# A change to a kernel

A Trainium2 kernel in raw Bass. Each change is traced through the code before it is run; then its result is given, and at the end why.

## The kernel

This version passes the check below. Lines that stand in the diff are not repeated here, as marked.

~~~python
from contextlib import ExitStack
import concourse.bass as bass
import numpy as np
from concourse import mybir
ALU = mybir.AluOpType
ACT = mybir.ActivationFunctionType
F32 = mybir.dt.float32
F32R = mybir.dt.float32r
I32 = mybir.dt.int32
P = 128
FIELDS, DIM = 40, 64
DUOS = FIELDS // 2
BLOCK = 512
SUB = BLOCK // P
# ... lines 15 to 27 stand in the diff
FIRST_TILE = {i: min(t for t, (f, _) in enumerate(TILES) if f == i) for i in range(FIELDS - 1)}
LAST_TILE = {i: max(t for t, (f, _) in enumerate(TILES) if f == i) for i in range(FIELDS - 1)}
def pair_index(i, j):
    return i * (2 * FIELDS - i - 1) // 2 + j - i - 1
def z_place(t):
    k, r = divmod(t, 64)
    strips = 4 if k < ZK - 1 else 3
    return k, r % strips, 2 * (r // strips)
def duo_tiles_before(n):
    return n * n
def w1_rows(n_dense):
    rows = np.zeros((P, ZK), np.int32)
    for t, (i, m) in enumerate(TILES):
        k, strip, r = z_place(t)
        for par in range(2):
            j = 2 * m + par
            if j > i:
                rows[32 * strip + r + par, k] = pair_index(i, j)
    n_pairs = FIELDS * (FIELDS - 1) // 2
    rows[DENSE_ROW:DENSE_ROW + n_dense, ZK - 1] = n_pairs + np.arange(n_dense)
    return rows
def chunk_segments(c):
    out, t = [], CHUNK * c
    while t < CHUNK * (c + 1):
        i = TILES[t][0]
        n = min(LAST_TILE[i] + 1, CHUNK * (c + 1)) - t
        m_low = TILES[t + n - 1][1]
        out.append((t - CHUNK * c, i, m_low, n))
        t += n
    return out
def weight_place(t):
    c = t // CHUNK
    for pos, i, m_low, n in chunk_segments(c):
        if TILES[t][0] == i:
            return c % W_SLOTS, pos + TILES[t][1] - m_low
    raise AssertionError
# ... lines 64 to 102 stand in the diff
    H1, H2 = W_top2.shape
# ... lines 104 to 116 stand in the diff
        def sb(name, shape, dt=F32):
            return ctx.enter_context(nc.sbuf_tensor(name, shape, dt))
        def psum(name, shape):
# ... lines 120 to 130 stand in the diff
        raw_or_h1 = sb("raw_or_h1", [P, 4, BLOCK])
        prod = sb("prod", [P, PROD_SLOTS, 2, BLOCK])
        z_sb = sb("z_sb", [P, ZK, BLOCK])
        h2_sb = sb("h2_sb", [P, M2, BLOCK])
        y_row = sb("y_row", [P, BLOCK])
        w1_sb = sb("w1_sb", [P, ZK, H1])
        w2_sb = sb("w2_sb", [P, M1, H2])
        w3_sb = sb("w3_sb", [P, M2])
        b1_sb = sb("b1_sb", [P, M1])
        b2_sb = sb("b2_sb", [P, M2])
        ident = sb("ident", [P, P])
        ones_both = sb("ones_both", [P, 62])
        ones_odd = sb("ones_odd", [P, 62])
        dense_all = sb("dense_all", [P, NS, N_DENSE])
        dense_blk = sb("dense_blk", [P, SUB, N_DENSE])
        ids_all = sb("ids_all", [P, NS, FIELDS], I32)
        ids_blk = [sb(f"ids_blk{h}", [P, SUB, FIELDS // 2], I32) for h in range(2)]
        w1_ids = sb("w1_ids", [P, ZK], I32)
        raw = raw_or_h1[0:DIM].rearrange("p a b -> p (a b)").rearrange("p (s c) -> p s c", s=2)
        h1_sb = raw_or_h1
        w_split = nc.dram_tensor("w_split", (CHUNKS, P, CHUNK * P), F32, kind="Internal").ap()
        ids_in = sem("ids_in")
        w1_ids_in = sem("w1_ids_in")
        dense_in = sem("dense_in")
        mlp_in = sem("mlp_in")
        w1_in = sem("w1_in")
        rows_in = [sem(f"rows_in{m}") for m in range(DUOS)]
        raw_in = [sem(f"raw_in{s}") for s in range(2)]
        w_in = [sem(f"w_in{s}") for s in range(W_SLOTS)]
        w_out = [sem(f"w_out{s}") for s in range(W_SLOTS)]
        ids_copied = sem("ids_copied")
        rows_free = sem("rows_free")
        ident_zero = sem("ident_zero")
        ident_done = sem("ident_done")
        ones_zero = sem("ones_zero")
        ones_done = sem("ones_done")
        whi_done = sem("whi_done")
        wlo_done = sem("wlo_done")
# ... lines 169 to 174 stand in the diff
        prods_done = sem("prods_done")
        sums_done = sem("sums_done")
        z_read = sem("z_read")
        y_done = sem("y_done")
        y_out = sem("y_out")
        block = ctx.enter_context(nc.Block())
        @block.sync
        def _(sp):
            sp.dma_start(ids_all[:], ids.rearrange("(s p) f -> p s f", p=P)).then_inc(ids_in, 16)
            def load_raw(c):
                for pos, i, m_low, n in chunk_segments(c):
                    dst = raw[:, c % 2, pos * P:(pos + n) * P].rearrange("d (q e) -> d q e", e=DIM)
                    first, skip = 2 * m_low, 0
                    if first == i == 0:
                        sp.dma_start(dst[:, 0], W_pair[0]).then_inc(raw_in[c % 2], 16)
                        first, skip = 1, 1
                    lo = pair_index(i, first)
                    sp.dma_start(dst[:, skip:], W_pair[lo:lo + 2 * n - skip].rearrange(
                        "q d e -> d q e")).then_inc(raw_in[c % 2], 16)
            for c in range(CHUNKS + 1):
                if c < CHUNKS:
                    if c >= 2:
                        sp.wait_ge(wlo_done, c - 1)
                    load_raw(c)
                if c == 1:
                    sp.dma_start(w2_sb[:], W_top2.rearrange("(k p) n -> p k n", p=P)).then_inc(mlp_in, 16)
                    sp.dma_start(w3_sb[:], W_top3.rearrange("(k p) o -> p (k o)", p=P), allow_slow_non_contiguous=True).then_inc(mlp_in, 16)
                    sp.dma_start(b1_sb[:], b_top1.rearrange("(m p) -> p m", p=P), allow_slow_non_contiguous=True).then_inc(mlp_in, 16)
                    sp.dma_start(b2_sb[:], b_top2.rearrange("(m p) -> p m", p=P), allow_slow_non_contiguous=True).then_inc(mlp_in, 16)
                    sp.dma_start(w1_ids[:], w1_row_ids).then_inc(w1_ids_in, 16)
                    sp.dma_start(dense_all[:], dense_ctx.rearrange("(s p) f -> p s f", p=P)).then_inc(dense_in, 16)
                if c >= 1:
                    sp.wait_ge(wlo_done, c)
                    sp.dma_start(w_split[c - 1], w_ring[:, (c - 1) % W_SLOTS, :].bitcast(F32)).then_inc(
                        w_out[(c - 1) % W_SLOTS], 16)
            for s in range(W_SLOTS):
                sp.wait_ge(w_out[s], 16 * (CHUNKS // W_SLOTS))
            with sp.Fori(1, NB) as b:
                for c in range(CHUNKS):
                    freed = NT * b + CHUNK * (c + 1 - W_SLOTS)
                    sp.wait_ge(mains_done, freed)
                    sp.dma_start(w_ring[:, c % W_SLOTS, :].bitcast(F32), w_split[c]).then_inc(
                        w_in[c % W_SLOTS], 16)
        @block.gpsimd
        def _(pool):
            nc.gpsimd.memset(ident[:], 0.0).then_inc(ident_zero, 1)
            pool.wait_ge(ident_zero, 1)
            nc.gpsimd.affine_select(out=ident[:], in_=ident[:], compare_op=ALU.not_equal, fill=1.0,
                                    base=0, pattern=[[-1, P]], channel_multiplier=1).then_inc(ident_done, 1)
            def copy_ids(b, half):
                nc.gpsimd.tensor_copy(
                    ids_blk[half][:],
# ... lines 227 to 312 stand in the diff
                            pe.wait_ge(wlo_done, c + 1)
# ... lines 314 to 343 stand in the diff
            def mlp(b, ev, use):
                bank = turn_bank(b, use)
# ... lines 346 to 368 stand in the diff
                bank = turn_bank(b, use)
                pe.wait_ge(dense_copied, b + 1)
                for s in range(SUB):
                    op = pe.transpose(bank[0:N_DENSE, s * P:(s + 1) * P], dense_blk[:, s, :], ident[:])
                op.then_inc(turned, 1)
# ... lines 374 to 397 stand in the diff
            nc.vector.memset(z_sb[DENSE_ROW:P, ZK - 1, :], 0.0).then_inc(ones_zero, 1)
            nc.vector.memset(ones_odd[:], 0.0).then_inc(ones_zero, 1)
            dve.wait_ge(ones_zero, 2)
            nc.vector.memset(ones_both[0:DIM, 30:31], 1.0)
            nc.vector.memset(ones_both[DIM:P, 31:32], 1.0)
            nc.vector.memset(ones_odd[DIM:P, 31:32], 1.0).then_inc(ones_done, 1)
            def weight_low(c):
                dve.wait_ge(whi_done, c + 1)
                slot = w_ring[:, c % W_SLOTS, :]
                nc.vector.tensor_tensor(slot[DIM:P], raw[:, c % 2, :], slot[0:DIM].bitcast(F32),
                                        ALU.subtract).then_inc(wlo_done, 1)
# ... lines 409 to 426 stand in the diff
                else:
                    nc.vector.tensor_tensor(prod[:, q % PROD_SLOTS, 0], u_ps[:, bank, :], x_exact[:, n0, :], ALU.mult)
                    op = nc.vector.tensor_tensor(prod[:, q % PROD_SLOTS, 1], u_ps[:, bank + 1, :],
                                                 x_exact[:, n1, :], ALU.mult)
                op.then_inc(prods_done, 1)
            for q in range(PAIRS2):
                products(0, q, uses_first)
            with dve.Fori(1, NB) as b:
                for q in range(PAIRS2):
                    products(b, q, uses_later)
        @block.scalar
        def _(act):
            def weight_high(c):
                act.wait_ge(raw_in[c % 2], 16 * RAW_DMAS[c])
                if c >= W_SLOTS:
# ... lines 442 to 506 stand in the diff
                    act.wait_ge(y_out, 16 * b)
                nc.scalar.copy(z_sb[DENSE_ROW:DENSE_ROW + N_DENSE, ZK - 1, :], bank[0:N_DENSE]).then_inc(turn_read, 1)
            def copy_dense(b):
                if not isinstance(b, int):
# ... lines 511 to 532 stand in the diff
                        mlp(b, ev, uses[ev])
            for c in WEIGHTS_AT[0]:
                weight_high(c)
            act.wait_ge(dense_in, 16)
            act.wait_ge(mlp_in, 64)
            act.wait_ge(ones_zero, 2)
            run_block(0, order_first, uses_first)
# ... lines 540 to 558 stand in the diff
    nc = bacc.Bacc("TRN2", target_bir_lowering=False, num_devices=1)
    arrays = {}
    def dram(name, a):
        arrays[name] = np.ascontiguousarray(a)
        return nc.dram_tensor(name, a.shape, mybir.dt.from_np(arrays[name].dtype), kind="ExternalInput").ap()
    args = {k: dram("in_" + k, np.asarray(v)) for k, v in inputs.items()}
    tables = [args[f"tbl_{f}"] for f in range(FIELDS)]
    rows = dram("w1_row_ids", w1_rows(args["dense_ctx"].shape[1]))
    out = nc.dram_tensor("out_y", (args["dense_ctx"].shape[0], 1), F32, kind="ExternalOutput").ap()
    dlrm_tower(nc, args["dense_ctx"], args["ids"], tables, args["W_top1"], args["b_top1"], args["W_top2"],
               args["b_top2"], args["W_top3"], args["L0_rec_W"], rows, out)
    r = run_bass_kernel_spmd(nc, [arrays], core_ids=[0])
    return r.results[0]["out_y"]
~~~

## The check

Each version is built for the chip and then run in the instruction-level simulator with its race detector on. The run must end, and the outputs must be finite and agree with the reference within bounds. A version can fail by a data race, a semaphore race, a deadlock, NaN or inf, wrong values, a read of memory that it has not written, or a refusal by the build. The simulator fills memory that was never written with NaN and refuses most reads of bytes that still belong to an earlier tile.

## Change 1, to the kernel above

~~~diff
--- before.py
+++ after.py
@@ -15,13 +15,17 @@
 CHUNK = 8
 W_SLOTS = 5
 STACK_DUOS = 3
-PROD_SLOTS = 4
-LOOK = 3
+U_SLOTS = 3
+PROD_SLOTS = 8
+AHEAD = 13
+LOOK = 2
 TILES = [(i, m) for i in range(FIELDS - 2, -1, -1) for m in range(DUOS - 1, (i + 1) // 2 - 1, -1)]
 NT = len(TILES)
-GROUPS = NT // 4
+GROUP = 8
+GROUPS = NT // GROUP
 PAIRS2 = NT // 2
 CHUNKS = NT // CHUNK
+K_GROUPS = 64 // GROUP
 ZK = -(-NT // 64)
 Z_LAST = NT - 64 * (ZK - 1)
 DENSE_ROW = 96
@@ -64,39 +68,35 @@
 def order_of_block(with_mlp):
     duo_at = {}
     for n in range(DUOS):
-        g = duo_tiles_before(n) // 4 - LOOK
+        g = duo_tiles_before(n) // GROUP - LOOK
         if n >= STACK_DUOS:
-            g = max(g, (duo_tiles_before(n - STACK_DUOS + 1) - 1) // 4 + 1)
-        duo_at.setdefault(max(g, 0), []).append(("duo", n))
-    mlp_at = {0: [("l1", 0)], 1: [("l1", 1)], 2: [("l1", 2)], 3: [("l1", 3)],
-              5: [("l2", 0)], 6: [("l2", 1)], 8: [("l3", 0)], 9: [("l3", 1)]}
+            g = max(g, (duo_tiles_before(n - STACK_DUOS + 1) - 1) // GROUP + 1)
+        assert g <= duo_tiles_before(n) // GROUP
+        duo_at.setdefault(max(g, 0), []).append(n)
+    mlp_at = {0: ("l1", 0), 1: ("l1", 1), 2: ("l1", 2), 3: ("l1", 3), 4: ("l2", 0), 5: ("l2", 1), 7: ("l3", 0)}
     out = []
     for g in range(GROUPS):
-        out += duo_at.get(g, [])
+        duos = duo_at.get(g, [])
+        for k, n in enumerate(duos):
+            out.append(("duo", n))
+            if k:
+                out.append(("stack", n - 1))
+        if duos:
+            out.append(("stack", duos[-1]))
         out.append(("main", g))
         if g:
             out.append(("sum", g - 1))
-        if with_mlp:
-            out += mlp_at.get(g, [])
-        if g == GROUPS - 8:
-            out.append(("dense",))
+        if with_mlp and g in mlp_at:
+            out.append(mlp_at[g])
+        if g == GROUPS - 4:
+            out.append(("dense", 0))
     return out + [("sum", GROUPS - 1)]
 def fields_of(n):
     m = DUOS - 1 - n
     return [f for f in (2 * m + 1, 2 * m) if f < FIELDS - 1]
 def turn_uses(order):
-    uses, u = {}, 0
-    for ev in order:
-        if ev[0] == "duo":
-            uses[("T", ev[1])] = u
-            u += 1
-            for f in fields_of(ev[1]):
-                uses[("E", f)] = u
-                u += 1
-        elif ev[0] in ("l1", "l2", "l3", "dense"):
-            uses[ev] = u
-            u += 1
-    return uses, u
+    events = [ev for ev in order if ev[0] in ("duo", "l1", "l2", "l3", "dense")]
+    return {ev: u for u, ev in enumerate(events)}
 def dlrm_tower(nc, dense_ctx, ids, tables, W_top1, b_top1, W_top2, b_top2, W_top3, W_pair,
                w1_row_ids, out):
     BATCH, N_DENSE = dense_ctx.shape
@@ -104,13 +104,12 @@
     M1, M2 = H1 // P, H2 // P
     NB = BATCH // BLOCK
     NS = BATCH // P
-    assert M1 == 4 and M2 == 2 and GROUPS * 4 == NT and CHUNKS * CHUNK == NT
+    assert M1 == 4 and M2 == 2 and GROUPS * GROUP == NT and CHUNKS * CHUNK == NT
     order_first = order_of_block(False)
     order_later = order_of_block(True)
-    uses_first, n_first = turn_uses(order_first)
-    uses_later, n_later = turn_uses(order_later)
-    assert all(n_first - uses_first["E", f] == n_later - uses_later["E", f] for f in range(6))
-    assert n_later % 2 == 0
+    uses_first, uses_later = turn_uses(order_first), turn_uses(order_later)
+    uses_last = {ev: u for u, ev in enumerate(LAST_MLP)}
+    n_first, n_later = len(uses_first), len(uses_later)
     def turns_before(b):
         return 0 if isinstance(b, int) and b == 0 else b * n_later + (n_first - n_later)
     with ExitStack() as ctx:
@@ -120,11 +119,10 @@
             return ctx.enter_context(nc.psum_tensor(name, shape, F32))
         def sem(name):
             return ctx.enter_context(nc.semaphore(name))
-        u_ps = psum("u_ps", [P, 4, BLOCK])
-        z_ps = psum("z_ps", [P, 2, BLOCK])
-        turn_ps = psum("turn_ps", [P, 2, BLOCK])
+        u_ps = psum("u_ps", [P, 2 * U_SLOTS, BLOCK])
+        z_ps = psum("z_ps", [P, BLOCK])
+        turn_ps = psum("turn_ps", [P, BLOCK])
         rows = sb("rows", [P, DUOS, SUB, P])
-        halves = sb("halves", [P, STACK_DUOS, SUB, 2, 2 * DIM])
         x_exact = sb("x_exact", [P, DUOS, BLOCK])
         x_stack = sb("x_stack", [P, 2 * STACK_DUOS, 2, BLOCK], F32R)
         w_ring = sb("w_ring", [P, W_SLOTS, CHUNK * P], F32R)
@@ -169,6 +167,7 @@
         hi_done = sem("hi_done")
         lo_done = sem("lo_done")
         dense_copied = sem("dense_copied")
+        stack_done = sem("stack_done")
         turned = sem("turned")
         turn_read = sem("turn_read")
         mains_done = sem("mains_done")
@@ -227,86 +226,88 @@
                     ids_all[:, bass.ds(b * SUB, SUB), (1 - half) * FIELDS // 2:(2 - half) * FIELDS // 2],
                 ).then_inc(ids_copied, 1)
                 pool.wait_ge(ids_copied, 2 * b + half + 1)
-            def gather(n):
+            def gather(n, par):
                 m = DUOS - 1 - n
                 half = n // (DUOS // 2)
-                for par in (1, 0):
-                    f = 2 * m + par
-                    for s in range(SUB):
-                        at = f - (1 - half) * FIELDS // 2
-                        nc.gpsimd.indirect_dma_start(
-                            rows[:, m, s, par * DIM:(par + 1) * DIM], None, tables[f],
-                            bass.IndirectOffsetOnAxis(ap=ids_blk[half][:, s, at:at + 1], axis=0),
-                        ).then_inc(rows_in[m], 16)
+                f = 2 * m + par
+                at = f - (1 - half) * FIELDS // 2
+                for s in range(SUB):
+                    nc.gpsimd.indirect_dma_start(
+                        rows[:, m, s, par * DIM:(par + 1) * DIM], None, tables[f],
+                        bass.IndirectOffsetOnAxis(ap=ids_blk[half][:, s, at:at + 1], axis=0),
+                    ).then_inc(rows_in[m], 16)
             def low_half(b, n):
-                m = DUOS - 1 - n
-                slot = halves[:, n % STACK_DUOS]
                 pool.wait_ge(hi_done, DUOS * b + n + 1)
-                nc.gpsimd.tensor_tensor(
-                    slot[:, :, :, DIM:2 * DIM], rows[:, m].rearrange("p s (h d) -> p s h d", h=2),
-                    slot[:, :, :, 0:DIM], ALU.subtract).then_inc(lo_done, 1)
+                for f in fields_of(n):
+                    at, (hi, lo) = (slice(0, DIM), (0, 1)) if f % 2 == 0 else (slice(DIM, P), (1, 0))
+                    x = x_stack[at, 2 * (n % STACK_DUOS) + f % 2]
+                    op = nc.gpsimd.tensor_tensor(x[:, lo, :], x_exact[at, n, :], x[:, hi, :].bitcast(F32),
+                                                 ALU.subtract)
+                op.then_inc(lo_done, 1)
             pool.wait_ge(ids_in, 16)
             for n in range(DUOS):
                 if n % (DUOS // 2) == 0:
                     copy_ids(0, n // (DUOS // 2))
-                gather(n)
+                gather(n, 1)
+                if n >= 1:
+                    low_half(0, n - 1)
+                gather(n, 0)
                 if n == 4:
                     pool.wait_ge(w1_ids_in, 16)
                     for k in range(ZK):
                         nc.gpsimd.indirect_dma_start(
                             w1_sb[:, k, :], None, W_top1,
                             bass.IndirectOffsetOnAxis(ap=w1_ids[:, k:k + 1], axis=0)).then_inc(w1_in, 16)
-                if n >= 1:
-                    low_half(0, n - 1)
             low_half(0, DUOS - 1)
             def gather_next(b, n, uses):
-                m = DUOS - 1 - n
                 if n % (DUOS // 2) == 0:
                     half = n // (DUOS // 2)
                     for k in range(DUOS // 2):
                         pool.wait_ge(rows_in[DUOS - 1 - half * (DUOS // 2) - k], 2 * SUB * 16 * b)
                     copy_ids(b, half)
-                pool.wait_ge(turned, turns_before(b - 1) + uses["E", fields_of(n)[-1]] + 1)
-                pool.wait_ge(lo_done, DUOS * (b - 1) + n + 1)
+                pool.wait_ge(turned, turns_before(b - 1) + uses["duo", n] + 1)
                 pool.sem_inc(rows_free, 1)
-                gather(n)
+                gather(n, 1)
+                gather(n, 0)
+            for n in range(AHEAD):
+                gather_next(1, n, uses_first)
+            def rest_of_block(b, n, uses_before):
+                low_half(b, n)
+                if 0 <= n - 6 < DUOS - AHEAD:
+                    gather_next(b, n - 6 + AHEAD, uses_before)
+            def next_block(b, n, uses):
+                for k in range(DUOS - AHEAD + 6, n + 1)[-1:]:
+                    first = 2 * (k - (DUOS - AHEAD + 6))
+                    for nxt in range(first, min(first + 2, AHEAD)):
+                        gather_next(b + 1, nxt, uses)
             for n in range(DUOS):
-                gather_next(1, n, uses_first)
-            with pool.Fori(1, NB - 1) as b:
-                nxt = 0
+                rest_of_block(1, n, uses_first)
+                next_block(1, n, uses_later)
+            with pool.Fori(2, NB - 1) as b:
                 for n in range(DUOS):
-                    low_half(b, n)
-                    for _ in range(0 if n < 7 else 1 if n < 13 else 2):
-                        gather_next(b + 1, nxt, uses_later)
-                        nxt += 1
+                    rest_of_block(b, n, uses_later)
+                    next_block(b, n, uses_later)
             for n in range(DUOS):
-                low_half(NB - 1, n)
+                rest_of_block(NB - 1, n, uses_later)
         @block.tensor
         def _(pe):
             def turn_bank(b, use):
-                if not (isinstance(b, int) and b == 0 and use < 2):
-                    pe.wait_ge(turn_read, turns_before(b) + use - 1)
-                return turn_ps[:, (use + (n_first if not isinstance(b, int) or b else 0)) % 2, :]
-            def duo(b, n, uses):
+                if not (isinstance(b, int) and b == 0 and use == 0):
+                    pe.wait_ge(turn_read, turns_before(b) + use)
+                return turn_ps
+            def duo(b, n, use):
                 m = DUOS - 1 - n
-                bank = turn_bank(b, uses["T", n])
+                bank = turn_bank(b, use)
                 pe.wait_ge(rows_in[m], 2 * SUB * 16 * (b + 1))
                 for s in range(SUB):
                     op = pe.transpose(bank[:, s * P:(s + 1) * P], rows[:, m, s, :], ident[:])
                 op.then_inc(turned, 1)
-                for f in fields_of(n):
-                    bank = turn_bank(b, uses["E", f])
-                    if f == fields_of(n)[0]:
-                        pe.wait_ge(lo_done, DUOS * b + n + 1)
-                    for s in range(SUB):
-                        op = pe.transpose(bank[:, s * P:(s + 1) * P],
-                                          halves[:, n % STACK_DUOS, s, f % 2, :], ident[:])
-                    op.then_inc(turned, 1)
             def main(b, g, uses):
                 first = isinstance(b, int)
-                for t in range(4 * g, 4 * g + 4):
+                for t in range(GROUP * g, GROUP * g + GROUP):
                     i, m = TILES[t]
                     c = t // CHUNK
+                    q = t // 2
                     if t % CHUNK == 0:
                         if first:
                             pe.wait_ge(whi_done, c + 1)
@@ -314,30 +315,34 @@
                         else:
                             pe.wait_ge(w_in[c % W_SLOTS],
                                        b * (16 * CHUNKS // W_SLOTS) + 16 * (c // W_SLOTS + 1 - CHUNKS // W_SLOTS))
-                    if t == FIRST_TILE[i]:
-                        pe.wait_ge(turn_read, turns_before(b) + uses["E", i] + 1)
-                    if t % 2 == 0 and not (first and t < 4):
-                        pe.wait_ge(prods_done, PAIRS2 * b + t // 2 - 1)
+                    n = DUOS - 1 - i // 2
+                    if t == duo_tiles_before(n):
+                        pe.wait_ge(stack_done, DUOS * b + n + 1)
+                    if t % 2 == 0 and q >= U_SLOTS:
+                        pe.wait_ge(prods_done, PAIRS2 * b + q - U_SLOTS + 1)
+                    elif t % 2 == 0 and not first:
+                        held = max(h for h in range(PAIRS2) if h % U_SLOTS == q)
+                        pe.wait_ge(prods_done, PAIRS2 * b + held - PAIRS2 + 1)
                     slot, pos = weight_place(t)
                     w = w_ring[:, slot, pos * P:(pos + 1) * P]
-                    n = DUOS - 1 - i // 2
                     x = x_stack[:, 2 * (n % STACK_DUOS) + i % 2]
-                    pe.matmul(u_ps[:, t % 4, :], w, x[:, 0, :], start=True, stop=False)
-                    pe.matmul(u_ps[:, t % 4, :], w, x[:, 1, :], start=False, stop=True).then_inc(mains_done, 1)
+                    u = u_ps[:, 2 * (q % U_SLOTS) + t % 2, :]
+                    pe.matmul(u, w, x[:, 0, :], start=True, stop=False)
+                    pe.matmul(u, w, x[:, 1, :], start=False, stop=True).then_inc(mains_done, 1)
             def sums(b, g):
                 first = isinstance(b, int)
-                for t in range(4 * g, 4 * g + 4):
+                for t in range(GROUP * g, GROUP * g + GROUP):
                     i, m = TILES[t]
                     k, strip, row = z_place(t)
                     if t % 2 == 0:
                         pe.wait_ge(prods_done, PAIRS2 * b + t // 2 + 1)
-                    if t == 64 * k and not (first and k < 2):
-                        pe.wait_ge(z_read, ZK * b + (k - 1 if k else 0))
+                    if t == 64 * k and not (first and k == 0):
+                        pe.wait_ge(z_read, ZK * b + k)
                     ones = ones_odd if i == 2 * m else ones_both
                     strips = 4 if k < ZK - 1 else 3
                     r = t - 64 * k
                     tiles = 64 if k < ZK - 1 else Z_LAST
-                    op = pe.matmul(z_ps[32 * strip:32 * strip + 32, k % 2, :], ones[:, 30 - row:62 - row],
+                    op = pe.matmul(z_ps[32 * strip:32 * strip + 32, :], ones[:, 30 - row:62 - row],
                                    prod[:, t // 2 % PROD_SLOTS, t % 2, :],
                                    start=(r < strips), stop=(r >= tiles - strips))
                 op.then_inc(sums_done, 1)
@@ -346,23 +351,18 @@
                 if ev[0] == "l1":
                     if ev[1] == 0:
                         pe.wait_ge(z_read, ZK * b)
-                        pe.wait_ge(turn_read, turns_before(b))
-                        if isinstance(b, int) or True:
-                            pe.wait_ge(w1_in, 16 * ZK)
-                            pe.wait_ge(mlp_in, 64)
+                        pe.wait_ge(w1_in, 16 * ZK)
+                        pe.wait_ge(mlp_in, 64)
                     cols = slice(ev[1] * P, (ev[1] + 1) * P)
                     for k in range(ZK):
-                        op = pe.matmul(bank, w1_sb[:, k, cols], z_sb[:, k, :], start=(k == 0), stop=(k == ZK - 1))
+                        op = pe.matmul(bank[:], w1_sb[:, k, cols], z_sb[:, k, :], start=(k == 0), stop=(k == ZK - 1))
                 elif ev[0] == "l2":
-                    pe.wait_ge(turn_read, turns_before(b) + MLP_USE["l1", M1 - 1](b) + 1)
                     cols = slice(ev[1] * P, (ev[1] + 1) * P)
                     for k in range(M1):
-                        op = pe.matmul(bank, w2_sb[:, k, cols], h1_sb[:, k, :], start=(k == 0), stop=(k == M1 - 1))
+                        op = pe.matmul(bank[:], w2_sb[:, k, cols], h1_sb[:, k, :], start=(k == 0), stop=(k == M1 - 1))
                 else:
-                    pe.wait_ge(turn_read, turns_before(b) + MLP_USE["l2", M2 - 1](b) + 1)
-                    half = slice(ev[1] * BLOCK // 2, (ev[1] + 1) * BLOCK // 2)
                     for k in range(M2):
-                        op = pe.matmul(bank[0:1, 0:BLOCK // 2], w3_sb[:, k:k + 1], h2_sb[:, k, half],
+                        op = pe.matmul(bank[0:1, :], w3_sb[:, k:k + 1], h2_sb[:, k, :],
                                        start=(k == 0), stop=(k == M2 - 1))
                 op.then_inc(turned, 1)
             def dense(b, use):
@@ -374,24 +374,22 @@
             def run_block(b, order, uses):
                 for ev in order:
                     if ev[0] == "duo":
-                        duo(b, ev[1], uses)
+                        duo(b, ev[1], uses[ev])
                     elif ev[0] == "main":
                         main(b, ev[1], uses)
                     elif ev[0] == "sum":
                         sums(b, ev[1])
                     elif ev[0] == "dense":
                         dense(b, uses[ev])
-                    else:
+                    elif ev[0] != "stack":
                         mlp(b, ev, uses[ev])
-            MLP_USE = {ev: (lambda b, ev=ev: last_uses[ev] if isinstance(b, int) else uses_later[ev])
-                       for ev in uses_later if ev[0] in ("l1", "l2")}
             pe.wait_ge(ident_done, 1)
             pe.wait_ge(ones_done, 1)
             run_block(0, order_first, uses_first)
             with pe.Fori(1, NB) as b:
                 run_block(b, order_later, uses_later)
             for ev in LAST_MLP:
-                mlp(NB, ev, last_uses[ev])
+                mlp(NB, ev, uses_last[ev])
         @block.vector
         def _(dve):
             nc.vector.memset(ones_both[:], 0.0)
@@ -409,18 +407,18 @@
             def products(b, q, uses):
                 first = isinstance(b, int)
                 t = 2 * q
-                if first and t % 4 == 0:
-                    for c in WEIGHTS_AT.get(t // 4, []):
+                if first and t % GROUP == 0:
+                    for c in WEIGHTS_AT.get(t // GROUP, []):
                         weight_low(c)
                 for tt in (t, t + 1):
                     n = DUOS - 1 - TILES[tt][1]
                     if TILES[tt][0] == 2 * TILES[tt][1]:
-                        dve.wait_ge(turn_read, turns_before(b) + uses["T", n] + 1)
+                        dve.wait_ge(turn_read, turns_before(b) + uses["duo", n] + 1)
                 dve.wait_ge(mains_done, NT * b + t + 2)
                 if not (first and q < PROD_SLOTS):
-                    dve.wait_ge(sums_done, GROUPS * b + (q - PROD_SLOTS) // 2 + 1)
+                    dve.wait_ge(sums_done, GROUPS * b + (t - 2 * PROD_SLOTS) // GROUP + 1)
                 n0, n1 = (DUOS - 1 - TILES[tt][1] for tt in (t, t + 1))
-                bank = t % 4
+                bank = 2 * (q % U_SLOTS)
                 if n1 == n0 + 1:
                     op = nc.vector.tensor_tensor(prod[:, q % PROD_SLOTS], u_ps[:, bank:bank + 2, :],
                                                  x_exact[:, n0:n0 + 2, :], ALU.mult)
@@ -442,65 +440,57 @@
                     act.wait_ge(mains_done, CHUNK * (c - W_SLOTS + 1))
                     act.wait_ge(w_out[c % W_SLOTS], 16 * (c // W_SLOTS))
                 nc.scalar.copy(w_ring[0:DIM, c % W_SLOTS, :], raw[:, c % 2, :]).then_inc(whi_done, 1)
-            def high_half(b, n):
-                m = DUOS - 1 - n
-                act.wait_ge(rows_in[m], 2 * SUB * 16 * (b + 1))
-                if n >= STACK_DUOS:
-                    uses = uses_first if isinstance(b, int) else uses_later
-                    act.wait_ge(turned, turns_before(b) + uses["E", fields_of(n - STACK_DUOS)[-1]] + 1)
-                elif not isinstance(b, int):
-                    held = max(h for h in range(DUOS) if h % STACK_DUOS == n)
-                    act.wait_ge(turned, turns_before(b) - n_later + uses_later["E", fields_of(held)[-1]] + 1)
-                nc.scalar.copy(halves[:, n % STACK_DUOS, :, :, 0:DIM].bitcast(F32R),
-                               rows[:, m].rearrange("p s (h d) -> p s h d", h=2)).then_inc(hi_done, 1)
             def turn_bank(b, use):
                 act.wait_ge(turned, turns_before(b) + use + 1)
-                return turn_ps[:, (use + (n_first if not isinstance(b, int) or b else 0)) % 2, :]
-            def duo(b, n, uses):
+                return turn_ps
+            def duo(b, n, use):
                 first = isinstance(b, int)
-                if not first and n + 2 < DUOS:
-                    high_half(b, n + 2)
-                bank = turn_bank(b, uses["T", n])
+                bank = turn_bank(b, use)
                 if not first:
                     t = FIRST_TILE[0] + n
                     act.wait_ge(prods_done, PAIRS2 * (b - 1) + t // 2 + 1)
-                nc.scalar.copy(x_exact[:, n, :], bank).then_inc(turn_read, 1)
+                nc.scalar.copy(x_exact[:, n, :], bank[:]).then_inc(turn_read, 1)
+                if n >= STACK_DUOS:
+                    act.wait_ge(mains_done, NT * b + duo_tiles_before(n - STACK_DUOS + 1))
+                elif not first:
+                    held = max(h for h in range(DUOS) if h % STACK_DUOS == n)
+                    act.wait_ge(mains_done, NT * (b - 1) + duo_tiles_before(held + 1))
+                act.wait_ge(turn_read, turns_before(b) + use + 1)
                 for f in fields_of(n):
-                    bank = turn_bank(b, uses["E", f])
+                    at, hi = (slice(0, DIM), 0) if f % 2 == 0 else (slice(DIM, P), 1)
                     x = x_stack[:, 2 * (n % STACK_DUOS) + f % 2]
-                    if n >= STACK_DUOS:
-                        act.wait_ge(mains_done, NT * b + duo_tiles_before(n - STACK_DUOS + 1))
-                    elif not first:
-                        held = max(h for h in range(DUOS) if h % STACK_DUOS == n)
-                        act.wait_ge(mains_done, NT * (b - 1) + duo_tiles_before(held + 1))
-                    nc.scalar.copy(x[:, 0, :], bank)
-                    nc.scalar.copy(x[0:DIM, 1, :], bank[DIM:P])
-                    nc.scalar.copy(x[DIM:P, 1, :], bank[0:DIM]).then_inc(turn_read, 1)
-                if first and n + 1 < DUOS:
-                    high_half(b, n + 1)
+                    op = nc.scalar.copy(x[at, hi, :], x_exact[at, n, :])
+                op.then_inc(hi_done, 1)
+                for f in fields_of(n):
+                    at, to, hi = (slice(0, DIM), slice(DIM, P), 0) if f % 2 == 0 else (slice(DIM, P), slice(0, DIM), 1)
+                    x = x_stack[:, 2 * (n % STACK_DUOS) + f % 2]
+                    nc.scalar.copy(x[to, 1 - hi, :], x_exact[at, n, :])
+            def stack(b, n):
+                act.wait_ge(lo_done, DUOS * b + n + 1)
+                for f in fields_of(n):
+                    at, to, hi = (slice(0, DIM), slice(DIM, P), 0) if f % 2 == 0 else (slice(DIM, P), slice(0, DIM), 1)
+                    x = x_stack[:, 2 * (n % STACK_DUOS) + f % 2]
+                    op = nc.scalar.copy(x[to, hi, :], x[at, 1 - hi, :])
+                op.then_inc(stack_done, 1)
             def move_z(b, k):
-                act.wait_ge(sums_done, GROUPS * b + min(16 * (k + 1), GROUPS))
-                if k < ZK - 1:
-                    nc.scalar.copy(z_sb[:, k, :], z_ps[:, k % 2, :]).then_inc(z_read, 1)
-                else:
-                    nc.scalar.copy(z_sb[0:DENSE_ROW, k, :], z_ps[0:DENSE_ROW, k % 2, :]).then_inc(z_read, 1)
+                act.wait_ge(sums_done, GROUPS * b + min(K_GROUPS * (k + 1), GROUPS))
+                rows_used = P if k < ZK - 1 else DENSE_ROW
+                nc.scalar.copy(z_sb[0:rows_used, k, :], z_ps[0:rows_used, :]).then_inc(z_read, 1)
             def mlp(b, ev, use):
                 bank = turn_bank(b, use)
                 if ev[0] == "l1":
                     if ev[1] == 0:
                         act.wait_ge(wlo_done, CHUNKS)
-                    nc.scalar.activation(h1_sb[:, ev[1], :], bank, ACT.Relu,
+                    nc.scalar.activation(h1_sb[:, ev[1], :], bank[:], ACT.Relu,
                                          bias=b1_sb[:, ev[1]:ev[1] + 1]).then_inc(turn_read, 1)
                 elif ev[0] == "l2":
-                    nc.scalar.activation(h2_sb[:, ev[1], :], bank, ACT.Relu,
+                    nc.scalar.activation(h2_sb[:, ev[1], :], bank[:], ACT.Relu,
                                          bias=b2_sb[:, ev[1]:ev[1] + 1]).then_inc(turn_read, 1)
                 else:
-                    half = slice(ev[1] * BLOCK // 2, (ev[1] + 1) * BLOCK // 2)
-                    nc.scalar.copy(y_row[0:1, half], bank[0:1, 0:BLOCK // 2]).then_inc(turn_read, 1)
-                    if ev[1] == 1:
-                        act.wait_ge(turn_read, turns_before(b) + use + 1)
-                        act.dma_start(out.rearrange("n o -> o n")[:, bass.ds((b - 1) * BLOCK, BLOCK)],
-                                      y_row[0:1, :]).then_inc(y_out, 16)
+                    nc.scalar.copy(y_row[0:1, :], bank[0:1, :]).then_inc(turn_read, 1)
+                    act.wait_ge(turn_read, turns_before(b) + use + 1)
+                    act.dma_start(out.rearrange("n o -> o n")[:, bass.ds((b - 1) * BLOCK, BLOCK)],
+                                  y_row[0:1, :]).then_inc(y_out, 16)
             def dense(b, use):
                 bank = turn_bank(b, use)
                 if not isinstance(b, int):
@@ -511,22 +501,21 @@
                     act.wait_ge(turned, turns_before(b))
                 nc.scalar.copy(dense_blk[:], dense_all[:, bass.ds(b * SUB, SUB), :]).then_inc(dense_copied, 1)
             def run_block(b, order, uses):
-                high_half(b, 0)
-                if not isinstance(b, int):
-                    high_half(b, 1)
                 for ev in order:
                     if ev[0] == "duo":
-                        duo(b, ev[1], uses)
+                        duo(b, ev[1], uses[ev])
+                    elif ev[0] == "stack":
+                        stack(b, ev[1])
                     elif ev[0] == "main":
                         if isinstance(b, int):
                             for c in WEIGHTS_AT.get(ev[1] + 1, []):
                                 weight_high(c)
-                        if ev[1] == 12:
+                        if ev[1] == 6:
                             copy_dense(b)
                     elif ev[0] == "sum":
                         g = ev[1]
-                        if g % 16 == 15 or g == GROUPS - 1:
-                            move_z(b, g // 16)
+                        if g % K_GROUPS == K_GROUPS - 1 or g == GROUPS - 1:
+                            move_z(b, g // K_GROUPS)
                     elif ev[0] == "dense":
                         dense(b, uses[ev])
                     else:
@@ -540,19 +529,18 @@
             with act.Fori(1, NB) as b:
                 run_block(b, order_later, uses_later)
             for ev in LAST_MLP:
-                mlp(NB, ev, last_uses[ev])
+                mlp(NB, ev, uses_last[ev])
             act.wait_ge(y_out, 16 * NB)
 WEIGHTS_AT = {}
 for _c in range(CHUNKS):
-    WEIGHTS_AT.setdefault(max(0, 2 * _c - 6), []).append(_c)
-_dmas = [len(chunk_segments(c)) + (c == CHUNKS - 1 and False) for c in range(CHUNKS)]
+    WEIGHTS_AT.setdefault(max(0, _c - W_SLOTS + 2), []).append(_c)
+_dmas = [len(chunk_segments(c)) for c in range(CHUNKS)]
 for _c in range(CHUNKS):
     for _pos, _i, _m, _n in chunk_segments(_c):
         if _i == 0 and _m == 0:
             _dmas[_c] += 1
 RAW_DMAS = [sum(_dmas[c % 2:c + 1:2]) for c in range(CHUNKS)]
-LAST_MLP = [("l1", 0), ("l1", 1), ("l1", 2), ("l1", 3), ("l2", 0), ("l2", 1), ("l3", 0), ("l3", 1)]
-last_uses = {ev: u for u, ev in enumerate(LAST_MLP)}
+LAST_MLP = [("l1", 0), ("l1", 1), ("l1", 2), ("l1", 3), ("l2", 0), ("l2", 1), ("l3", 0)]
 def kernel(**inputs):
     import concourse.bacc as bacc
     from concourse.bass_utils import run_bass_kernel_spmd
~~~

### Trace

1. Hunks in order.
- Constants: `PROD_SLOTS` 4→8, `GROUP` 8, `U_SLOTS` 3, `AHEAD` 13, `LOOK` 2.
- `order_of_block`, `turn_uses`: "stack" events added, one turn per duo, one l3.
- Asserts, `uses_last`.
- PSUM: `u_ps` 6 banks, `z_ps` 1, `turn_ps` 1; `halves` removed.
- New semaphore `stack_done`.
- Pool: `low_half` writes `x_stack`; new gather schedule; `lo_done` wait in `gather_next` dropped.
- PE: single turn bank, E transposes removed, new `main` and `sums` waits.
- PE `mlp`: three `turn_read` waits dropped.
- DVE: `sums_done` formula, `bank`.
- ACT: `high_half` removed, `duo` and `stack` fill `x_stack`, `move_z`, l3.
- `WEIGHTS_AT`, `LAST_MLP`.

2. Counts. NT = 2·(1+…+19)+20 = 400, GROUPS = CHUNKS = 50, PAIRS2 = 200, ZK = 7, K_GROUPS = 8, n_first = 21, n_later = 28. PSUM: 6+1+1 = 8 banks, exactly what exists. Duo groups for n = 0..19: 0,0,0,1,1,2,2,4,6,8,10,13,16,19,22,26,30,34,38,43. The assert is tightest at n = 3, where 1 ≤ 9//8 = 1 holds.

3. SBUF bytes per partition. `halves` frees 3·4·2·128·4 = 12288; `prod` grows 16384→32768. Net growth is 4096. With H1 = 512, H2 = 256: rows 40960, x_exact 40960, x_stack 24576, w_ring 20480, raw_or_h1 8192, prod 32768, z_sb 14336, h2_sb 4096, y_row 2048, w1_sb 14336, w2_sb 4096, w3/b1/b2 32, ident 512, ones 496, ids_blk 640, w1_ids 28. The sum is 208556. The Trainium skill, "SBUF — State Buffer", gives about 208 KiB usable. That leaves about 4,300 for `ids_all` (160·NS), `dense_all` (4·NS·N_DENSE) and `dense_blk` (16·N_DENSE); the passing version had about 8,400. At NS = 16, `ids_all` takes 2560 and the dense tensors fit up to about N_DENSE = 20. At NS = 32, `ids_all` alone takes 5120 and overflows, while the old version still fits there up to about N_DENSE = 22. At NS = 64 the old version would not fit. BATCH and N_DENSE are not printed, so the overflow is possible, not shown.

4. Values in `x_stack`. Even f: ACT writes high to `[0:64,0]` and `[64:128,1]`, Pool writes low to `[0:64,1]`, `stack` copies it to `[64:128,0]`. Odd f: high to `[64:128,1]` and `[0:64,0]`, low to `[64:128,0]`, copied to `[0:64,1]`. With weight high on 0:64 and low on 64:128, the two matmuls give hi·hi+lo·lo and hi·lo+lo·hi. All four quarters are written before the matmuls read them.

5. Ordering on `x_stack`. Does Pool read high too early? `pool.wait_ge(hi_done, DUOS * b + n + 1)` closes it, and ACT waits on its own `turn_read` before reading `x_exact`. ACT's unsignalled copies to `x[to, 1 - hi]` lie on the other partition half from Pool's accesses. They precede the copy carrying `stack_done` on ACT's queue, which the Trainium skill, "PSUM — Partial Sum Buffer", calls strict FIFO. PE waits for `stack_done` at t = n². Slot reuse: duo 3 needs `mains_done` ≥ 1, duo 5 ≥ 9, duo 6 ≥ 16; duos 5 and 6 sit after groups 0 and 1 with their 16 mains, so they can be met. Pool's write follows through `hi_done`. Pool's read of `x_exact` is seen by ACT through `lo_done` in `stack` before the next block overwrites it.

6. New operands. Pool's `tensor_tensor` has all operands in SBUF and both inputs on partitions `at`. Its output is F32R, where it was F32 before. `stack` reads `x[at, 1 - hi, :]` as F32R with no `.bitcast(F32)`, unlike the other engine reads of F32R tensors. The Trainium skill does not say whether either form is accepted; this stays open.

7. `u_ps`. Pair q uses banks 2(q%3) and the next. q = 3 waits `prods_done` ≥ 1, the product of pair 0, the earlier holder. q = 199 waits 197, pair 196, also slot 1. In later blocks held = 198, 199, 197 for q = 0, 1, 2, giving 200b−1, 200b, 200b−2. DVE reads only after `mains_done` ≥ t+2, so no bank is shared in time.

8. `prod` and cycles. Group g's products need `sums_done` ≥ 50b+g−1, that is sum g−2, the last reader of those slots. At t < 8 of a later block this is 50b−1, sum 48, which read slots 192%8 = 0 to 3. Main g needs products up to 4g, which need sum g−2, issued after main g−1. The chain always points backwards.

9. `z_ps`. Sum 8k waits `z_read` ≥ 7b+k, the move of k−1. ACT moves at sum 7, 15, …, 47 and 49, after `sums_done` ≥ 8, …, 48, 50: seven moves a block. `z_sb[:, 0]` is overwritten after sum 7, which PE issues after the l1 events of groups 0 to 3.

10. Turn bank. `pe.wait_ge(turn_read, turns_before(b) + use)` requires every earlier turn to have been read. It covers the three dropped waits: dense before l1, h1 before l2, h2 before l3. ACT reads after `turned` ≥ use+1. One engine increments each semaphore, once a turn.

11. Pool schedule. Block 0: `gather(1, 0)` follows `low_half(0, 0)`, which needs only duo 0; duo n always has its last rows issued after low half n−1. Block 1 gathers 0..12 are issued first. `rest_of_block` n = 6..12 gathers 13..19; `next_block` n = 13 gives 0,1, n = 18 gives 10,11, n = 19 gives 12. Each nxt ≤ n, so the `turned` wait is on a duo already past. `copy_ids` of half 1 waits for `rows_in` ≥ 128 times the block number, from gathers issued by n = 12 of the block before. `ids_copied` runs 1,2,3,4 in order. PE is now the only reader of `rows`, so the dropped `lo_done` wait protected nothing that remains. The schedule needs NB ≥ 4.

12. Weights. `WEIGHTS_AT[0]` = 0..3; at main g ACT runs `weight_high(g + 4)`, which for c ≥ 5 needs `mains_done` ≥ 8g and raw chunk c. The load needs `wlo_done` ≥ c−1, produced by DVE at the start of group g−1. Chunk 49 is handled at main 45. Every wait refers to earlier work.

13. Weighing. The trace found no race, cycle, unwritten read or wrong value. What remains lies at the build: SBUF grows by 4096 bytes and leaves about 4,300 for tensors that scale with the batch, an overflow at NS = 32 and a narrow fit at NS = 16; second come the two F32R operand forms of step 6. Should the build accept both, the riskiest access is Pool's write into `x_stack`, closed by the `hi_done` wait, and the version would pass. A refusal by the build is forecast, by a small margin over a pass.

Verdict before the run: the build refuses it (chance of passing: 40 in 100).

### Result

The version failed with a data race.

~~~text
RaceCondition: Serialization hazard (Pool instruction with Q7 core 4 reading SBUF partitions 64-79 then Pool instruction with Q7 core 0 reading SBUF partitions 64-79): the earlier instruction completes at semaphore $122 >= 64 and engine Pool has only waited for $122 >= 0 when the current instruction issues; two Q7 cores both reading, or both writing, the same 16 SBUF partitions at the same time can corrupt data and hang the Pool engine (seen on trn2 hardware). Make the Pool engine wait for the earlier instruction's completion before it issues the current one.
Earlier instruction:
I-571 :  PL DMACopy out=[dt.float32@rows_set+9152:[[10240, 128], [1, 64]]] in=[dt.float32@in_tbl_35_set:[[64, 1000], [1, 64]], dt.int32@ids_blk0_set+75:[[80, 128], [1, 1]], R[Pool_last_index_569]] queue=qPoolDynamic mode=Copy oob_is_err=True cce_op=AluOpType.bypass single_packet=False ant_dge_precooked=False  update:S[rows_in17]+=16
Current instruction:
I-573 :  PL TensorTensor wait:S[hi_done]>=2 out=[dt.float32r@x_stack_set+396288:[[6144, 64], [1, 512]]] in=[dt.float32@x_exact_set+655872:[[10240, 64], [1, 512]], dt.float32@x_stack_set+396800:[[6144, 64], [1, 512]]] op=AluOpType.subtract 
~~~

## Trying a fix

I-571 is the fourth gather of field 35 (`gather(2, 1)`, `rows_in17` to 64); its Q7 core 4 reads `ids_blk0` on partitions 64-79. I-573 is field 37 in `low_half(0, 1)`, which waits only for `hi_done` 2. Its `x_exact[at, n, :]` starts at partition 64 because odd fields take `slice(DIM, P)`; cores are counted from there, so core 0 reads 64-79. `low_half(0, 0)` escaped: `fields_of(0)` holds only 38. The rewritten `low_half` line set this off, and each odd field beside a gather or `copy_ids` repeats it. Waiting would need gather completion before and `lo_done` after each odd subtract. Starting at partition 0 removes the mismatch everywhere, if `x[:, 1]` is filled full width and the lower half of `x[:, 0]` is rewritten after `lo_done`.

~~~diff
--- before.py
+++ after.py
@@ -240,5 +240,5 @@
                 pool.wait_ge(hi_done, DUOS * b + n + 1)
                 for f in fields_of(n):
-                    at, (hi, lo) = (slice(0, DIM), (0, 1)) if f % 2 == 0 else (slice(DIM, P), (1, 0))
+                    at, (hi, lo) = (slice(0, DIM), (0, 1)) if f % 2 == 0 else (slice(0, P), (1, 0))
                     x = x_stack[at, 2 * (n % STACK_DUOS) + f % 2]
                     op = nc.gpsimd.tensor_tensor(x[:, lo, :], x_exact[at, n, :], x[:, hi, :].bitcast(F32),
@@ -458,12 +458,8 @@
                 act.wait_ge(turn_read, turns_before(b) + use + 1)
                 for f in fields_of(n):
-                    at, hi = (slice(0, DIM), 0) if f % 2 == 0 else (slice(DIM, P), 1)
+                    at, hi = (slice(0, DIM), 0) if f % 2 == 0 else (slice(0, P), 1)
                     x = x_stack[:, 2 * (n % STACK_DUOS) + f % 2]
                     op = nc.scalar.copy(x[at, hi, :], x_exact[at, n, :])
                 op.then_inc(hi_done, 1)
-                for f in fields_of(n):
-                    at, to, hi = (slice(0, DIM), slice(DIM, P), 0) if f % 2 == 0 else (slice(DIM, P), slice(0, DIM), 1)
-                    x = x_stack[:, 2 * (n % STACK_DUOS) + f % 2]
-                    nc.scalar.copy(x[to, 1 - hi, :], x_exact[at, n, :])
             def stack(b, n):
                 act.wait_ge(lo_done, DUOS * b + n + 1)
@@ -471,4 +467,5 @@
                     at, to, hi = (slice(0, DIM), slice(DIM, P), 0) if f % 2 == 0 else (slice(DIM, P), slice(0, DIM), 1)
                     x = x_stack[:, 2 * (n % STACK_DUOS) + f % 2]
+                    nc.scalar.copy(x[to, 1 - hi, :], x_exact[at, n, :])
                     op = nc.scalar.copy(x[to, hi, :], x[at, 1 - hi, :])
                 op.then_inc(stack_done, 1)
~~~

Every printed Pool operand now starts at partition 0, so each core keeps its own 16 partitions. For odd fields the lower half briefly holds the even field's high and low parts, both written and finite. `stack` replaces them after `lo_done` and before `stack_done`, which PE awaits. No tensor or semaphore count changes. The risk is a later fault that this early stop hid, in the gather schedule or the single turn bank; the recount finds none. Chance of passing: 72 in 100.

The patched version passed the check.

The run confirms that the message is gone and that no second fault stops this check; it was not run on a chip. The patch cures the fault: all operands of both subtracts now start at partition 0. It gives up the overlap of ScalarE's second high copies with Pool's subtract. For even fields that order is more than needed: their copy writes only partitions 64-127, which Pool's even subtract neither reads nor writes, and could stay in `duo`.

## Why change 1 failed

The rule comes from the message: two Q7 cores may not both read, or both write, the same 16 partitions at once. The Trainium skill, "GPSIMD Engine Reference", adds that consecutive Pool instructions are no barrier between cores.

The original `low_half` also followed gathers unwaited, but its operands started at partition 0, so the cores matched. The message says that this can corrupt data and hang the Pool engine, as seen on trn2 hardware.

The trace in hindsight. Step 6 says of the new instruction's operands "Pool's `tensor_tensor` has all operands in SBUF and both inputs on partitions `at`". It took no account of the neighbouring Pool instructions and never asked which cores serve an operand starting at partition 64. Step 11 followed the Pool schedule for counts, cycles and the dropped `lo_done` wait, but never compared neighbouring Pool instructions. The printed code showed both facts: `slice(DIM, P)` in `low_half`, and `gather(n, 1)` directly before `low_half(0, n - 1)` with no `rows_in` wait between them.

Step 13 found "no race", and the run showed one. Step 13 also called Pool's write into `x_stack` closed by the `hi_done` wait: that wait orders the data from ScalarE, but nothing in it holds the subtract behind the gather. The forecast of a refusal by the build was wrong too. The sum of step 3, 208556 bytes, recounts correctly, but the overflow did not occur: the failing version was built and ran as far as the race. Both F32R forms of step 6 stand in that version and in the patched version, which passed, so the build accepts them. Step 6's "unlike the other engine reads of F32R tensors" was false as well: the matmuls in `main` read `w` and `x` as F32R with no bitcast.

To carry over. When a change moves the start partition of a Pool compute instruction's operands, list the Pool instructions before and after it, indirect DMAs and their index reads included. Count the cores from each operand's start, and check for a completion wait wherever two different cores both read, or both write, the same 16 partitions, or one uses bytes that the other writes.
